# A change to a kernel

A Trainium2 kernel in raw Bass. Each change is traced through the code before it is run; then its result is given, and at the end why.

## The inputs

From the reference program:

~~~python
kernel_name = 'mk_gnn_preln_d2_gnn_r8_310ea3'
~~~

The reference program's inputs, by name, type and shape:

~~~text
x: float32 [6250, 64]
src: int32 [206250]
dst: int32 [206250]
L0_gnn_W1: float32 [64, 128]
L0_gnn_b1: float32 [128]
L0_gnn_W2: float32 [128, 128]
L0_gnn_b2: float32 [128]
L0_gnn_W3: float32 [128, 128]
L0_gnn_b3: float32 [128]
L0_gnn_W4: float32 [128, 64]
L0_gnn_b4: float32 [64]
L1_gnn_WM1: float32 [64, 128]
L1_gnn_bM1: float32 [128]
L1_gnn_WM2: float32 [128, 128]
L1_gnn_bM2: float32 [128]
L1_gnn_WM3: float32 [128, 64]
L1_gnn_bM3: float32 [64]
L1_gnn_WU1: float32 [128, 128]
L1_gnn_bU1: float32 [128]
L1_gnn_WU2: float32 [128, 128]
L1_gnn_bU2: float32 [128]
L1_gnn_WU3: float32 [128, 64]
L1_gnn_bU3: float32 [64]
~~~

## The kernel

This version passes the check below. Parts that the changes do not touch are left out, as marked.

~~~python
import numpy as np
import concourse.bass as bass
from concourse import mybir
from contextlib import ExitStack, contextmanager
FP32 = mybir.dt.float32
BF16 = mybir.dt.bfloat16
I32 = mybir.dt.int32
I16 = mybir.dt.int16
FP32R = mybir.dt.float32r
FP16 = mybir.dt.float16
U16 = mybir.dt.uint16
U8 = mybir.dt.uint8
# ... lines 13 to 47 left out
PIECE = 7
# ... lines 49 to 96 left out
        cut = sb("cut", [P, 1])
# ... lines 98 to 592 left out
RAW_RING = 4
WIDE_RING = 3
AHEAD = 2
EXPAND = counts_of(["pool"] * AHEAD + [("dve", "act")[(e % PIECES) % 2] for e in range(AHEAD, BLOCKS * PIECES)]
# ... lines 597 to 601 left out
LAST_PIECE = [LATER + ORDER[LATER:].index((b, PIECES - 1)) for b in range(BLOCKS)]
# ... lines 603 to 617 left out
def earlier(other, step, b):
    here = place(step, b), STEPS.index(step)
    return sum((place(other, c), STEPS.index(other)) < here for c in range(BLOCKS))
# ... lines 621 to 626 left out
def net(nc, sems, dram, xres, sums, hT, edges, seen_sums, ident, W, Bc, left, out, hints, checked_all, general_path):
    general_sync, general_gpsimd, general_vector, general_scalar, general_tensor = general_path
    with Phase(nc, "net", sems) as ph:
# ... lines 630 to 633 left out
        raw = [sb(f"raw{i}", [P, 4, PIECE, P], U8) for i in range(RAW_RING)]
        expanded = [sb(f"wide{i}", [P, 4, PIECE, P], FP32R) for i in range(WIDE_RING)]
# ... lines 636 to 650 left out
        cut = [hT[:, (2 + i) * 512:(3 + i) * 512].rearrange("p (w f) -> p w f", f=H) for i in range(2)]
# ... lines 652 to 669 left out
        raw_in = [ph.sem(f"raw_in{i}") for i in range(RAW_RING)]
        grown = {e: ph.sem(f"grown_by_{e}") for e in ("act", "dve", "pool")}
# ... lines 672 to 675 left out
        own_added = ph.sem("p1_own_added")
# ... lines 677 to 697 left out
        def nb(e):
            return size(ORDER[e][0])
        def size(b):
            return windows(b).stop - windows(b).start
        def lanes(b):
            t = 1 if size(b) % 2 else 2
            return t * F, size(b) // t * P
        def across(buffer, i, b):
            cols = lanes(b)[1]
            return buffer[:, 0:cols] if cols <= 2 * P else spare[:, i * 3 * P:i * 3 * P + cols]
        def by_turn(ap, b):
            return ap.rearrange("p (t j) f -> p j t f", t=lanes(b)[0] // F)
        def turned_view(ap, b):
            return ap[:, 0:size(b) * F].rearrange("p (j t f) -> p j t f", t=lanes(b)[0] // F, f=F)
        def halves(b):
            n = size(b)
            return (n, 0) if BLOCK_AT[b] % 2 else (n - n // 2, n // 2)
        def features_of(w, rows):
            return flat_sums[:, w * FX + 1 - w % 2:w * FX + 1 - w % 2 + rows]
        def half(b):
            return slice(2 * P * (b % 2), 2 * P * (b % 2 + 1))
        def slot(b, j):
            at = j if BLOCK_AT[b] % 2 else (j % 2) * halves(b)[0] + j // 2
            return slice(at * P, (at + 1) * P)
        def own_tiles(e):
            b, i = e // PIECES, e % PIECES
            return [(w - BLOCK_AT[b], w % PIECE) for w in range(BLOCK_AT[b], BLOCK_AT[b + 1]) if w // PIECE == i]
        own_pieces = [e for e in pieces(0) if own_tiles(e)]
        def expand(eng, issue, e):
            eng.wait_ge(raw_in[e % RAW_RING], 16 * (e // RAW_RING + 1))
            if e in own_pieces:
                eng.wait_ge(own_added, own_pieces.index(e) + 1)
            if e >= WIDE_RING:
                eng.wait_ge(used, e - WIDE_RING + 1)
            n = nb(e)
            return issue(expanded[e % WIDE_RING][:, 0:n, :, :].rearrange("p w a d -> p (w a d)"),
                         raw[e % RAW_RING][:, 0:n, :, :].rearrange("p w a d -> p (w a d)"))
        def store(sp, b):
            w = windows(b)
            sp.wait_ge(r_ready, b + 1)
            sp.dma_start(out[:, w.start * F:w.stop * F].rearrange("p (w f) -> p w f", f=F), xres[:, w, :]).then_inc(stored, 16)
        def flag(eng):
            eng.wait_ge(checked_all, 1)
            return eng.value_load(left[0:1, 0:1], min_val=0, max_val=1)
        with nc.Block() as block:
            @block.sync
            def _(sp):
                for e in range(2 * BLOCKS * PIECES):
                    if e >= RAW_RING:
                        engine, n = EXPAND[e - RAW_RING]
                        sp.wait_ge(grown[engine], n)
                    b, i = ORDER[e]
                    w = windows(b)
                    sp.dma_start(raw[e % RAW_RING][:, 0:nb(e), :, :].rearrange("p w a d -> p w (a d)"),
                                 dram["counts"][i, :, w, :]
                                 ).then_inc(raw_in[e % RAW_RING], 16)
                    if e >= LATER + 4 * PIECES and e % PIECES == 0:
                        store(sp, b - 4)
                for b in range(BLOCKS - 4, BLOCKS - 2):
                    store(sp, b)
                def last_stores():
                    for b in range(BLOCKS - 2, BLOCKS):
                        store(sp, b)
                    sp.wait_ge(stored, 16 * BLOCKS)
                general_sync(sp, flag(sp), last_stores)
            @block.gpsimd
            def _(pool):
                nc.gpsimd.memset(ones[:, :], 1.0).then_inc(check_consts, 1)
                nc.gpsimd.iota(node[:, :], [[P, NW]], TAG, 1, allow_small_or_imprecise_dtypes=True).then_inc(check_consts, 1)
                nc.gpsimd.iota(own[:, :], [[P, NW]], 0, 1, allow_small_or_imprecise_dtypes=True).then_inc(check_consts, 1)
                done = [0]
                def link(ins):
                    done[0] += 1
                    ins.then_inc(pool_steps, 1)
                    pool.wait_ge(pool_steps, done[0])
                def add_own(b):
                    for e in pieces(0)[b * PIECES:(b + 1) * PIECES]:
                        if e not in own_pieces:
                            continue
                        pool.wait_ge(raw_in[e % RAW_RING], 16 * (e // RAW_RING + 1))
                        for j, k in own_tiles(e):
# ... lines 779 to 784 stand in the diff
                    link(nc.gpsimd.tensor_copy(source, edges[:, w, :, 1]))
                    link(nc.gpsimd.tensor_tensor(source, source, own[:, w, None].broadcast_to([P, PIECE, RUN]), ALU.subtract))
                    link(nc.gpsimd.tensor_scalar(inside, source, 0.0, None, ALU.is_equal))
                    link(nc.gpsimd.tensor_copy(source, edges[:, w, :, 0]))
                    link(nc.gpsimd.tensor_tensor(source, source, inside, ALU.mult))
                    for half in (32, 16, 8, 4, 2):
                        link(nc.gpsimd.tensor_tensor(tagged[:, :, :, 0:half], tagged[:, :, :, 0:half], tagged[:, :, :, half:2 * half],
                                                     ALU.add))
                    nc.gpsimd.tensor_tensor(tally[:, 0:2, w], tagged[:, :, :, 0], tagged[:, :, :, 1], ALU.add).then_inc(tallied, 1)
                    pool.wait_ge(tallied, i + 1)
                nc.gpsimd.tensor_copy(ident_8[:, :], ident[:, :]).then_inc(check_consts, 1)
                pool.wait_ge(check_consts, 4)
                pool.wait_ge(check_consts, 4)
# ... lines 798 to 805 stand in the diff
                    if EXPAND[e][0] == "pool":
                        expand(pool, nc.gpsimd.tensor_copy, e).then_inc(grown["pool"], 1)
                general_gpsimd(pool, flag(pool))
            @block.vector
            def _(dve):
                v = nc.vector
                def grow(e):
                    expand(dve, v.tensor_copy, e).then_inc(grown["dve"], 1)
                v.memset(eps[:, :], 1e-5).then_inc(eps_set, 1)
                def bias0(b):
                    n = windows(b).stop - windows(b).start
                    dve.wait_ge(product_b, b + 1)
                    if b >= 2:
                        dve.wait_ge(split_done, b - 1)
                    v.tensor_tensor(biased[b % 2][:, 0:n, :], ps_mid[b % 2][:, 0:n * P].rearrange("p (w f) -> p w f", f=H),
                                    Bc["L0_gnn_b2r"][:, None, :].broadcast_to([P, n, H]), ALU.add).then_inc(biased_ready, 1)
                    dve.wait_ge(biased_ready, b + 1)
                    if b >= 2:
                        dve.wait_ge(high_done, b - 1)
                    v.tensor_scalar(cut[b % 2][:, 0:n, :].bitcast(I32), biased[b % 2][:, 0:n, :].bitcast(I32), -4096, None,
                                    ALU.bitwise_and).then_inc(cut_ready, 1)
                def split0(b):
                    w = windows(b)
                    n = w.stop - w.start
                    dve.wait_ge(high_done, b + 1)
                    v.scalar_tensor_tensor(first[:, w, H:2 * H], biased[b % 2][:, 0:n, :], 0.0, first[:, w, 0:H].bitcast(FP32),
                                           ALU.max, ALU.subtract).then_inc(split_done, 1)
                for s in range(BLOCKS + 1):
                    if s < BLOCKS:
                        bias0(s)
                    if s:
                        split0(s - 1)
                def split_weights():
                    twice = W["L1_gnn_WM1_twice"]
                    v.tensor_scalar(wm_high[:, :], twice[:, :].bitcast(I32), -4096, None, ALU.bitwise_and).then_inc(wm_ready, 1)
                    dve.wait_ge(wm_ready, 1)
                    v.tensor_copy(wm[0][:, :], wm_high[:, :].bitcast(FP32)).then_inc(wm_ready, 1)
                    v.tensor_tensor(wm[1][:, :], twice[:, :], wm_high[:, :].bitcast(FP32), ALU.subtract).then_inc(wm_ready, 1)
                def take_x(b):
                    n = size(b)
                    dve.wait_ge(used, PIECES * (b + 1))
                    if b:
                        dve.wait_ge(product3, b)
                    else:
                        dve.wait_ge(product_a, BLOCKS)
                    v.tensor_copy(xT[:, 0:n * P], ps_lo[(b + 1) % 2][:, 0:n * P]).then_inc(x_half, 1)
                    dve.wait_ge(x_half, b + 1)
                    v.tensor_tensor(xT[:, 0:n * P], xT[:, 0:n * P], ps_hi[(b + 1) % 2][:, 0:n * P], ALU.add).then_inc(x_ready, 1)
                def spread(row, b):
                    return stats[:, row, 0:size(b), None].broadcast_to([P, size(b), F])
                def flat(ap, b):
                    return ap[:, 0:size(b) * F].rearrange("p (w f) -> p w f", f=F)
                def centre(b):
                    w, n = windows(b), size(b)
                    dve.wait_ge(x1_turned, b + 1)
                    v.tensor_tensor(by_turn(xres[:, w, :], b), by_turn(xres[:, w, :], b), turned_view(ps_check, b), ALU.add).then_inc(x1_ready, 1)
                    dve.wait_ge(x1_ready, b + 1)
                    v.tensor_reduce(stats[:, 0, 0:n], by_turn(xres[:, w, :], b), AX.X, ALU.add).then_inc(n_sum, 1)
                    dve.wait_ge(n_sum, b + 1)
                    v.tensor_scalar(stats[:, 1, 0:n], stats[:, 0, 0:n], 1.0 / F, None, ALU.mult).then_inc(n_mean, 1)
                    dve.wait_ge(n_mean, b + 1)
                    if b:
                        dve.wait_ge(h1_turned, b)
                    v.tensor_tensor(flat(h1, b), by_turn(xres[:, w, :], b), spread(1, b), ALU.subtract).then_inc(n_centre, 1)
                def sum_squares(b):
                    dve.wait_ge(n_square, b + 1)
                    v.tensor_reduce(stats[:, 2, 0:size(b)], flat(squares, b), AX.X, ALU.add).then_inc(n_sqsum, 1)
                def scale(b):
                    n = size(b)
                    dve.wait_ge(n_root, b + 1)
                    v.reciprocal(stats[:, 4, 0:n], stats[:, 3, 0:n]).then_inc(n_inv, 1)
                    dve.wait_ge(n_inv, b + 1)
                    v.scalar_tensor_tensor(flat(h1, b), flat(h1, b), 0.0, spread(4, b), ALU.max, ALU.mult).then_inc(n_done, 1)
                def take_h1(b):
                    rows, cols = lanes(b)
                    dve.wait_ge(h1_turned, b + 1)
                    if b == 0:
                        dve.wait_ge(split_done, BLOCKS)
                    else:
                        dve.wait_ge(h1_upper, b)
# ... lines 886 to 959 left out
                for p in range(2 * LATER):
# ... lines 961 to 966 left out
                    if p - 1 in LAST_PIECE:
                        take_z(LAST_PIECE.index(p - 1))
# ... lines 969 to 980 left out
                    if p + AHEAD < 2 * LATER and EXPAND[p + AHEAD][0] == "dve":
                        grow(p + AHEAD)
# ... lines 983 to 1002 left out
            def _(act):
                def grow(e):
                    expand(act, lambda to, x: nc.scalar.activation(to, x, ACT.Identity), e).then_inc(grown["act"], 1)
# ... lines 1006 to 1070 left out
                for p in range(2 * LATER):
# ... lines 1072 to 1098 left out
                    if p + AHEAD < 2 * LATER and EXPAND[p + AHEAD][0] == "act":
                        grow(p + AHEAD)
# ... lines 1101 to 1114 left out
            def _(pe):
# ... lines 1116 to 1152 left out
                def use1(e):
                    b, i = ORDER[e]
                    engine, count = EXPAND[e]
                    pe.wait_ge(grown[engine], count)
# ... lines 1157 to 1162 left out
                    n = nb(e)
                    for k in range(PIECE):
                        c = i * PIECE + k
                        for ps, lo in ((ps_hi, 0), (ps_lo, H)):
                            last = nc.tensor.matmul(ps[(b + 1) % 2][:, 0:n * P], first[:, c, lo:lo + H],
                                                    expanded[e % WIDE_RING][:, 0:n, k, :], start=(c == 0), stop=(c == NW - 1))
                    last.then_inc(used, 1)
                def use2(e):
                    b, i = ORDER[e]
                    engine, count = EXPAND[e]
                    pe.wait_ge(grown[engine], count)
# ... lines 1174 to 1182 left out
                    n = nb(e)
                    for k in range(PIECE):
                        c = i * PIECE + k
                        last = nc.tensor.matmul(ps_z[b % 4][:, 0:n * P], second[:, c, :], expanded[e % WIDE_RING][:, 0:n, k, :],
# ... lines 1187 to 1631 left out
~~~

## The check

Each version is built for the chip and then run in the instruction-level simulator with its race detector on. The run must end, and the outputs must be finite and agree with the reference within bounds. A version can fail by a data race, a semaphore race, a deadlock, NaN or inf, wrong values, a read of memory that it has not written, or a refusal by the build. The simulator fills memory that was never written with NaN and refuses most reads of bytes that still belong to an earlier tile.

## Change 1, to the kernel above

~~~diff
--- before.py
+++ after.py
@@ -779,6 +779,12 @@
                             tile = raw[e % RAW_RING][:, j, k, :].bitcast(I32)
                             last = nc.gpsimd.tensor_tensor(tile, tile, ident_8[:, :].bitcast(I32), ALU.add)
                         last.then_inc(own_added, 1)
+                def expand_by_nodes(e):
+                    pool.wait_ge(raw_in[e], 16)
+                    pool.wait_ge(own_added, e + 1)
+                    for j in range(nb(e)):
+                        last = nc.gpsimd.tensor_copy(expanded[e][:, j, :, :], raw[e][:, j, :, :])
+                    return last
                 def tally_keys(i):
                     w = slice(i * PIECE, (i + 1) * PIECE)
                     inside, source = tagged[:, 0, :, :], tagged[:, 1, :, :]
@@ -798,8 +804,8 @@
                 for b in range(BLOCKS):
                     add_own(b)
                     if b == 0:
-                        expand(pool, nc.gpsimd.tensor_copy, 0).then_inc(grown["pool"], 1)
-                        expand(pool, nc.gpsimd.tensor_copy, 1).then_inc(grown["pool"], 1)
+                        for e in range(AHEAD):
+                            expand_by_nodes(e).then_inc(grown["pool"], 1)
                     if 1 <= b <= PIECES:
                         tally_keys(b - 1)
                 for e in pieces(1):
~~~

### Trace

1. Hunk one adds `expand_by_nodes(e)`. It waits on `raw_in[e]` for 16 and `own_added` for `e + 1`, then copies `raw[e][:, j, :, :]` (U8) into `expanded[e][:, j, :, :]` (FP32R) for each `j`, and returns the last copy. Hunk two replaces the two `expand(pool, ...)` calls for pieces 0 and 1 with `for e in range(AHEAD)`, AHEAD = 2, each result incrementing `grown["pool"]` by 1.

2. Slots. For e = 0 and 1, `e % RAW_RING` and `e % WIDE_RING` are both e (rings of 4 and 3), so `raw[e]` and `expanded[e]` name the same buffers as before. The old raw wait was `16 * (e // RAW_RING + 1)` = 16, which matches the new one. The old `used` wait applied only when `e >= WIDE_RING`, so its absence for e = 0 and 1 loses nothing.

3. Shapes. `raw` and `expanded` are `[P, 4, PIECE, P]`. Fixing j gives `[P, 7, 128]` on both sides, dimension 0 still being the partitions. The j loop runs over `nb(e)`, the same first n windows as the old flattened copy. Both tensors are in SBUF, where GpSimd may read and write, and the U8 to FP32R cast is the one the old call made. Bytes covered are the same.

4. Completion of several copies. Only the last copy increments `grown["pool"]`. Does that cover the earlier ones? Each Q7 core handles its own 16 partitions and goes through the copies in turn. The Trainium skill's GPSIMD Engine Reference says an instruction completes when all eight cores are done, writes having landed. Every core's earlier share therefore precedes its last share, and no copy reads another core's partitions. This raises no fault.

5. `own_added`. Old wait: `if e in own_pieces: eng.wait_ge(own_added, own_pieces.index(e) + 1)`. New wait: `pool.wait_ge(own_added, e + 1)`, with no membership test. The two agree only if piece e is an own piece with index e.

6. Piece 0: `b = e // PIECES` = 0 and i = 0. `own_tiles` selects windows w from `BLOCK_AT[0]` up to `BLOCK_AT[1]` with `w // PIECE == 0`. Block 0 holds at most 4 windows, because the raw tile has 4 in its second dimension and `nb(e)` slices it. Taking the first block to start at window 0, the windows are at most 0, 1, 2, 3, all with `w // 7 == 0`. Piece 0 is an own piece with index 0, so both forms wait for 1.

7. Piece 1: with more than one piece per block, b = 0 and i = 1. The filter wants `w // 7 == 1`, that is w from 7 to 13, and block 0 ends by window 4 at most. `own_tiles(1)` is empty, piece 1 is not in `own_pieces`, and the old code made no wait here. The new code waits for `own_added >= 2`.

8. What value does the semaphore hold there? In `add_own`, `last.then_inc(own_added, 1)` sits after the j loop, at that loop's level, so it fires once per own piece, not once per tile. `add_own(0)` goes through `pieces(0)[0:PIECES]`, skips each piece with `if e not in own_pieces: continue`, and increments for piece 0 only. The value is 1. If a block had only one piece, `add_own(0)` would still give just one increment.

9. Could the second increment arrive from elsewhere? It comes from `add_own(1)`, which is on the same Pool stream in the next trip of `for b in range(BLOCKS)`, after `expand_by_nodes(1)`. No printed line on another engine increments `own_added`; the tile adds are GpSimd's, and the other engines only wait on it through `expand`. The declarations of `pieces` and `BLOCK_AT` are left out, but the increment count follows from the block width of at most 4 against a piece of 7. Pool therefore stops at a value of 1, waiting for 2, its own later instruction being the only provider.

10. Knock-on. `grown["pool"]` stays at 1. SP at e = 5 waits for `EXPAND[1]`, which is ("pool", 2). PE in `use1(1)` waits for the same count and `used` stops advancing, so DVE and ACT starve in turn. No load or copy already issued is unordered, and no NaN or wrong value reaches an output first.

11. Weighing: ring slots, shapes, legality and the last-copy increment all close. The wait `own_added >= 2` before `add_own(1)` cannot be met on any schedule, and nothing else competes to be met earlier. The forecast is a deadlock on the Pool queue at piece 1.

Verdict before the run: it deadlocks (chance of passing: 3 in 100).

### Result

The version deadlocked.

~~~text
DeadlockException: Deadlock detected!
simulate(): machine quiescent with 21 timeline(s) still parked — deadlock:
  core 0 I-11124: parked on SemWait { wait: SyncWait { sync_type: semaphore, id: 190, ant_name: Some("net_grown_by_pool"), wait_mode: sem_ge_imm, wait_value: Some(2), wait_reg: None }, receive_overhead_ns: 0 }
  core 0 I-11604: parked on SemWait { wait: SyncWait { sync_type: semaphore, id: 201, ant_name: Some("net_p1_own_added"), wait_mode: sem_ge_imm, wait_value: Some(2), wait_reg: None }, receive_overhead_ns: 35 }
  core 0 I-12028: parked on SemWait { wait: SyncWait { sync_type: semaphore, id: 191, ant_name: Some("net_piece_used"), wait_mode: sem_ge_imm, wait_value: Some(2), wait_reg: None }, receive_overhead_ns: 7 }
[cut]
~~~

## Trying a fix

Steps 5 to 9 found this fault. The message ties to them: I-11604 is parked on net_p1_own_added for 2, the wait `own_added, e + 1` at e = 1; the waits for 2 on net_grown_by_pool and net_piece_used follow from it. A repair needs the membership test and index of `expand`.

~~~diff
--- before.py
+++ after.py
@@ -782,5 +782,6 @@
                 def expand_by_nodes(e):
                     pool.wait_ge(raw_in[e], 16)
-                    pool.wait_ge(own_added, e + 1)
+                    if e in own_pieces:
+                        pool.wait_ge(own_added, own_pieces.index(e) + 1)
                     for j in range(nb(e)):
                         last = nc.gpsimd.tensor_copy(expanded[e][:, j, :, :], raw[e][:, j, :, :])
~~~

Piece 0 waits for the one increment that `add_own(0)` has already issued, and piece 1 then waits only for its load, as in the passing version. The copies touch the same bytes, on the same partitions per core. The remaining risk is that only the last of each piece's copies increments `grown["pool"]`, so the race detector may not take the earlier copies as covered. In-order work on one queue speaks against that, and `add_own` likewise increments only after its last add. Chance of passing: 88 in 100.

The patched version passed the check.

The run confirms that the guarded wait removes the deadlock and that the single increment after several copies passes the race detector; the patched version was not run on a chip. The patch cures the fault: it keeps the per-window copies and gives up nothing of the change. Piece 1 has no addition to wait for, so no order is lost. Moving the call for piece 1 after `add_own(1)` is not shown to help. `add_own(1)` waits for loads numbered from `PIECES` on, and SP waits for `grown["pool"]` to reach 2 before load 5. If `PIECES`, whose value is left out, is 5 or more, the two waits would close another deadlock.

## Why change 1 failed

The rule comes from the code: a wait on a count must ask only for increments that can come without the waiting queue going on. `own_added` counts own pieces, not pieces, and its printed supplier is the Pool queue itself. Before the change, the membership test in `expand` and the position in `own_pieces` kept the count asked for equal to the count supplied. A chip would hang too (not run), since the wait precedes its only supplier in one instruction stream.

The trace in hindsight. The forecast of the trace was right. Steps 7 and 8 decided it, and step 9 found the supplier later on the same queue; all three hold.

Step 6 rested on the assumption "Taking the first block to start at window 0", and step 9 noted that the declarations of `pieces` and `BLOCK_AT` are left out. The runs do not print these values. The wait for 2 that stayed parked agrees with what the trace drew from them, that `add_own(0)` gives fewer than two increments.

The single increment after several copies, closed in step 4, also stands in the patched version, which passed.

To carry over. When a conditional, indexed wait such as `own_pieces.index(e) + 1` is rewritten as `e + 1`, count the increments actually issued before it for each e, including those where the producer skips, and check whether the missing one lies later on the waiting queue.
